# A change to a kernel

A Trainium2 kernel in Tile for eight cores. Each change is traced through the code before it is run; then its result is given, and at the end why.

## The inputs

From the reference program:

~~~python
kernel_name = 'mk_sandwich_d1_jaxref_r4_922294'
~~~

The reference program's inputs, by name, type and shape, before any split over the cores:

~~~text
L0_attn_x: bfloat16 [4, 2048, 256]
L0_attn_w_q: bfloat16 [256, 256]
L0_attn_w_k: bfloat16 [256, 256]
L0_attn_w_v: bfloat16 [256, 256]
L0_attn_w_o: bfloat16 [256, 256]
L0_attn_b_o: bfloat16 [256]
L0_ffn_gate_w: bfloat16 [8, 256]
L0_ffn_gate_b: bfloat16 [8]
L0_ffn_w1: bfloat16 [8, 512, 256]
L0_ffn_b1: bfloat16 [8, 512]
L0_ffn_w3: bfloat16 [8, 512, 256]
L0_ffn_b3: bfloat16 [8, 512]
L0_ffn_w2: bfloat16 [8, 256, 256]
L0_ffn_b2: bfloat16 [8, 256]
L0_ffn_sw1: bfloat16 [512, 256]
L0_ffn_sb1: bfloat16 [512]
L0_ffn_sw3: bfloat16 [512, 256]
L0_ffn_sb3: bfloat16 [512]
L0_ffn_sw2: bfloat16 [256, 256]
L0_ffn_sb2: bfloat16 [256]
~~~

## The kernel

This version passes the check below.

~~~python
from collections import deque
import numpy as np
import concourse.bass as bass
import concourse.tile as tile
from concourse import mybir
from concourse.kernels.custom_comms.mesh import tile_mesh_allgather_device
F32 = mybir.dt.float32
BF = mybir.dt.bfloat16
I32 = mybir.dt.int32
AF = mybir.ActivationFunctionType
OP = mybir.AluOpType
AX = mybir.AxisListType
D = 256
S = 2048
NQ = 1024
NE = 8
BIG = 3.0e38
ALL = [list(range(8))]
def input_shard_spec():
    e = ("core_a", "core_b", "hbm")
    return {
        "L0_attn_x": (("core_a", "core_b"), None, None),
        "L0_ffn_w1": (e, None, None),
        "L0_ffn_w3": (e, None, None),
        "L0_ffn_w2": (e, None, None),
        "L0_ffn_sw1": (e, None),
        "L0_ffn_sw3": (e, None),
        "L0_ffn_sw2": (e, None),
        "L0_ffn_b1": (e, None),
        "L0_ffn_b3": (e, None),
        "L0_ffn_sb1": (e,),
        "L0_ffn_sb3": (e,),
    }
def _key_tok(kt, c):
    p = np.arange(128)
    i = 64 * kt + (p % 64)
    return 2 * i + np.where(p < 64, c, 1 - c)
def _masks():
    m = np.zeros((2, 128, 192), np.float32)
    for c in range(2):
        k = _key_tok(2, c)[:, None]
        t = 2 * (128 + np.arange(64))[None, :] + c
        m[c, :, 0:64] = np.where(k <= t, BIG, 0.0)
        k = _key_tok(1, c)[:, None]
        t = 2 * np.arange(128)[None, :] + c
        m[c, :, 64:192] = np.where((k <= t) | ((k < 196) & (t < 196)), BIG, 0.0)
    return m
def _consts():
    c = np.zeros((128, 257), np.float32)
    c[:, 0:128] = np.eye(128)
    for j in range(4):
        c[32 * j + 16, 128 + 32 * j:128 + 32 * j + 32] = 1.0
        c[32 * j + 16, 256] = 1.0
    return c
def kernel(tc, ins, outs):
    nc = tc.nc
    nc_v, nc_s, nc_t, nc_g = nc.vector, nc.scalar, nc.tensor, nc.gpsimd
    x_in = ins["L0_attn_x"]
    out = outs[0]
    pid = nc.partition_id()
    par = pid % 2
    opar = 1 - par
    mask_d = nc.inline_tensor(_masks(), name="mask_c")
    const_d = nc.inline_tensor(_consts(), name="const_c")
    with tc.sbuf_pool(name="w", bufs=1) as wp, tc.sbuf_pool(name="mo", bufs=2) as mp, \
            tc.psum_pool(name="sc", bufs=2) as scp, tc.psum_pool(name="hp", bufs=2) as hp, \
            tc.psum_pool(name="yp", bufs=1) as yp, tc.psum_pool(name="vp", bufs=1) as vp, \
            tc.sbuf_pool(name="pp", bufs=10) as ppool:
        tmpc = tc.sbuf_pool(name="tmp", bufs=1)
        tp = tmpc.__enter__()
        xk = wp.tile([128, 16, D], BF, name="xk")
        xv = x_in[0].rearrange("(k i two) d -> two i k d", i=64, two=2)
        def load_x(a):
            nc.sync.dma_start(xk[0:64, a:a + 4, :], xv[bass.ds(par, 1), :, a:a + 4, :].rearrange("o i k d -> (o i) k d"))
            nc.sync.dma_start(xk[64:128, a:a + 4, :], xv[bass.ds(opar, 1), :, a:a + 4, :].rearrange("o i k d -> (o i) k d"))
        cst = wp.tile([128, 257], BF, name="cst")
        nc_g.dma_start(cst[:], const_d[:, :])
        load_x(0)
        wn = tp.tile([128, 4, 2, D], BF, name="wn")
        for n, k in enumerate(("w_q", "w_k", "w_v", "w_o")):
            nc.scalar.dma_start(wn[:, n], ins["L0_attn_" + k].rearrange("(a p) d -> p a d", p=128))
        en = tp.tile([128, 2, 4, D], BF, name="en")
        bcol = tp.tile([128, 2, 4, 1], BF, name="bcol")
        e2 = tp.tile([128, 2, D], BF, name="e2")
        sn = tp.tile([64, 2, D], BF, name="sn")
        scol = tp.tile([64, 2, 1], BF, name="scol")
        s2 = tp.tile([32, D], BF, name="s2")
        for n in range(2):
            k = ("1", "3")[n]
            ev_ = ins["L0_ffn_w" + k][0].rearrange("(a p two) d -> two p a d", p=128, two=2)
            bv_ = ins["L0_ffn_b" + k][0].rearrange("(a p two) -> two p a", p=128, two=2)
            sv = ins["L0_ffn_sw" + k].rearrange("(p two) d -> two p d", two=2)
            sb_ = ins["L0_ffn_sb" + k].rearrange("(p two) -> two p", two=2)
            for q in range(2):
                nc.scalar.dma_start(en[:, n, 2 * q:2 * q + 2], ev_[q])
                nc.sync.dma_start(bcol[:, n, 2 * q:2 * q + 2], bv_[q][:, :, None])
                nc.scalar.dma_start(sn[32 * q:32 * q + 32, n], sv[q])
                nc.sync.dma_start(scol[32 * q:32 * q + 32, n], sb_[q][:, None])
        nc.scalar.dma_start(e2[:], ins["L0_ffn_w2"][0].rearrange("(a p) f -> p a f", p=128))
        nc.scalar.dma_start(s2[:], ins["L0_ffn_sw2"][:, :])
        for a in range(4, 16, 4):
            load_x(a)
        xo = wp.tile([128, 8, D], BF, name="xo")
        xq = x_in[0].rearrange("(k i two) d -> two i k d", i=128, two=2)
        nc.sync.dma_start(xo[:], xq[bass.ds(par, 1)].rearrange("o i k d -> (o i) k d"))
        kone = wp.tile([128, 1], F32, name="kone")
        nc_v.tensor_copy(kone[:], cst[:, 256:257])
        msk = wp.tile([128, 192], BF, name="msk")
        nc_g.dma_start(msk[:], mask_d[bass.ds(par, 1), :, :].rearrange("o p f -> (o p) f"))
        ident = cst[:, 0:128]
        sel = cst[:, 128:256]
        gn = tp.tile([8, D], BF, name="gn")
        nc_g.dma_start(gn[:], ins["L0_ffn_gate_w"][:, :])
        gb = wp.tile([128, 8], F32, name="gb")
        nc_g.dma_start(gb[:], ins["L0_ffn_gate_b"][None, :].to_broadcast([128, 8]))
        b2n = wp.tile([9, D], BF, name="b2n")
        nc_g.dma_start(b2n[0:8], ins["L0_ffn_b2"][:, :])
        nc_g.dma_start(b2n[8:9], ins["L0_ffn_sb2"][None, :])
        def hb(shape, dt, name):
            return hp.tile(shape, dt, name=name, tag="h")
        def big(shape, dt, name):
            return scp.tile(shape, dt, name=name, tag="sc")
        ev = [0]
        def evac(o, i, bias=None):
            ev[0] += 1
            if ev[0] % 2 == 0:
                if bias is None:
                    nc_s.copy(o, i)
                else:
                    nc_s.activation(o, i, AF.Identity, bias=bias)
            else:
                if bias is None:
                    nc_v.tensor_copy(o, i)
                else:
                    nc_v.tensor_scalar(o, i, bias, None, OP.add)
        def rstd(v, n, tagp):
            ve = mp.tile([128, n], F32, name=tagp + "ve")
            y = mp.tile([128, n], F32, name=tagp + "y")
            t = mp.tile([128, n], F32, name=tagp + "t")
            nc_v.tensor_scalar(ve[:], v, 1e-5, None, OP.add)
            nc_v.tensor_scalar(y[:].bitcast(I32), ve[:].bitcast(I32), 1, None, OP.logical_shift_right)
            nc_v.tensor_scalar(y[:].bitcast(I32), y[:].bitcast(I32), -1.0, 1597463007.0, OP.mult, OP.add)
            for _ in range(3):
                nc_v.scalar_tensor_tensor(t[:], y[:], -0.5, y[:], OP.mult, OP.mult)
                nc_v.tensor_tensor(t[:], t[:], ve[:], OP.mult)
                nc_v.scalar_tensor_tensor(y[:], t[:], 1.5, y[:], OP.add, OP.mult)
            return y
        def stats(srcs, tagp):
            n = len(srcs)
            bs = mp.tile([128, n, 6], F32, name=tagp + "bs")
            mv = mp.tile([128, n, 2], F32, name=tagp + "mv")
            for i, s_ in enumerate(srcs):
                nc_v.bn_stats(bs[:, i, :], s_)
                nc_v.bn_aggr(mv[:, i, :], bs[:, i, :])
            return mv, rstd(mv[:, :, 1], n, tagp)
        wqk = wp.tile([128, 2, 2, 512], BF, name="wqk")
        nc_g.memset(wqk[:], 0.0)
        wv = wp.tile([128, 2, D], BF, name="wv")
        wo = wp.tile([128, 4, D], BF, name="wo")
        won = tp.tile([128, 2, 16, 32], BF, name="won")
        nc_g.memset(won[:], 0.0)
        KT = wp.tile([128, 4, S], BF, name="KT")
        QT = wp.tile([128, 4, NQ], BF, name="QT")
        V = wp.tile([128, 16, 16, 32], BF, name="V")
        nc_g.memset(V[:, :, :, 16:32], 0.0)
        nc_g.memset(V[:, :, :, 16:17], 1.0)
        def prep_attn():
            for n in (1, 0, 2):
                ps = big([128, 2, 2, 128], BF, "wtp")
                for dk in range(2):
                    for a in range(2):
                        nc_t.transpose(ps[:, dk, a, :], wn[:, n, a, 128 * dk:128 * dk + 128], ident)
                if n < 2:
                    for dk in range(2):
                        evac(wqk[:, n, dk].rearrange("p (h m) -> p h m", m=32)[:, :, 0:16],
                             ps[:, dk].rearrange("p a (h m) -> p (a h) m", m=16))
                else:
                    evac(wv[:].rearrange("p a f -> p (a f)"), ps[:].rearrange("p k a f -> p (k a f)"))
        def prep_wo():
            nc_v.tensor_copy(won[:, :, :, 0:16], wn[:, 3].rearrange("p a (h m) -> p a h m", m=16))
            for b in range(2):
                ps = hb([128, 2, 2, 128], BF, "wtp2")
                for g in range(2):
                    for a in range(2):
                        nc_t.transpose(ps[:, g, a, :], won[:, a].rearrange("p h m -> p (h m)")[:, 128 * (2 * b + g):128 * (2 * b + g) + 128], ident)
                evac(wo[:, 2 * b:2 * b + 2].rearrange("p g o -> p (g o)"), ps[:].rearrange("p g a o -> p (g a o)"))
            nc.sync.dma_start(wo[16:17, 0, :], ins["L0_attn_b_o"][None, :])
        def stage(a):
            ps_ = big if a == 0 else hb
            mv, rs = stats([xk[:, 4 * a + i, :] for i in range(4)], "l1")
            yield
            xl = mp.tile([128, 4, D], BF, name="xl")
            for i in range(4):
                eng = nc_v if a == 0 or i % 2 else nc_g
                eng.tensor_scalar(xl[:, i], xk[:, 4 * a + i], mv[:, i, 0:1], rs[:, i:i + 1], OP.subtract, OP.mult)
            yield
            xT = mp.tile([128, 2, 512], BF, name="xT")
            ps = ps_([128, 2, 4, 128], BF, "xtp")
            for i in range(4):
                for dk in range(2):
                    nc_t.transpose(ps[:, dk, i, :], xl[:, i, 128 * dk:128 * dk + 128], ident)
            for dk in range(2):
                evac(xT[:, dk], ps[:, dk].rearrange("p u f -> p (u f)"))
            yield
            c0 = 512 * a
            xq_ = [xT[:, dk].rearrange("p (k f) -> p k f", f=128)[:, :, 0:64] for dk in range(2)]
            for g in range(4):
                ps = ps_([128, 512], F32, "kps")
                for dk in range(2):
                    nc_t.matmul(ps[:], wqk[:, 1, dk, 128 * g:128 * g + 128], xT[:, dk], start=dk == 0, stop=dk == 1)
                evac(KT[:, g, c0:c0 + 512], ps[:], kone[:, 0:1])
                if g % 2:
                    yield
            for g in range(0, 4, 2):
                ps = ps_([128, 2, 256], F32, "qps")
                for w in range(2):
                    for dk in range(2):
                        nc_t.matmul(ps[:, w], wqk[:, 0, dk, 128 * (g + w):128 * (g + w) + 128], xq_[dk], start=dk == 0, stop=dk == 1)
                evac(QT[:, g:g + 2, 256 * a:256 * a + 256], ps[:])
            yield
            for u in range(0, 4, 2):
                ps = ps_([128, 2, D], F32, "vps")
                for w in range(2):
                    for dk in range(2):
                        nc_t.matmul(ps[:, w], xT[:, dk, 128 * (u + w):128 * (u + w) + 128], wv[:, dk], start=dk == 0, stop=dk == 1)
                evac(V[:, 4 * a + u:4 * a + u + 2, :, 0:16], ps[:].rearrange("p w (h m) -> p w h m", m=16))
            yield
        WC = 2880
        mine = tp.tile([128, WC], BF, name="mine")
        wall = wp.tile([128, 8, WC], BF, name="wall")
        wsh = wp.tile([128, 2, 2, 2, 256], BF, name="wsh")
        gT = wp.tile([128, 2, 8], BF, name="gT")
        def prep_experts():
            ec0 = tp.tile([128, 2, 4], F32, name="ec0")
            nc_v.tensor_copy(ec0[:], en[:, :, :, 0])
            for n in range(2):
                for t in range(4):
                    nc_v.tensor_scalar(en[:, n, t], en[:, n, t], ec0[:, n, t:t + 1], None, OP.subtract)
            nc_v.tensor_copy(en[:, :, :, 0:1], bcol[:])
            sc0 = tp.tile([64, 2], F32, name="sc0")
            nc_v.tensor_copy(sc0[:], sn[:, :, 0])
            for n in range(2):
                nc_v.tensor_scalar(sn[:, n], sn[:, n], sc0[:, n:n + 1], None, OP.subtract)
            nc_v.tensor_copy(sn[:, :, 0:1], scol[:])
            for n in range(2):
                for dk in range(2):
                    ps = hb([128, 4, 128], BF, "etp")
                    for t in range(4):
                        nc_t.transpose(ps[:, t], en[:, n, t, 128 * dk:128 * dk + 128], ident)
                    evac(mine[:, 1024 * n + 512 * dk:1024 * n + 512 * dk + 512], ps[:].rearrange("p t f -> p (t f)"))
            ps = hb([128, 2, 2, 128], BF, "etp2")
            for fk in range(2):
                for a in range(2):
                    nc_t.transpose(ps[:, fk, a], e2[:, a, 128 * fk:128 * fk + 128], ident)
            evac(mine[:, 2048:2560], ps[:].rearrange("p k a f -> p (k a f)"))
            ps = hb([128, 320], BF, "etp3")
            for n in range(2):
                for dk in range(2):
                    o_ = 128 * n + 64 * dk
                    nc_t.transpose(ps[:, o_:o_ + 64], sn[:, n, 128 * dk:128 * dk + 128], ident[0:64, 0:64])
            for fk in range(2):
                nc_t.transpose(ps[:, 256 + 32 * fk:256 + 32 * fk + 32], s2[:, 128 * fk:128 * fk + 128], ident[0:32, 0:32])
            evac(mine[:, 2560:2880], ps[:])
            tile_mesh_allgather_device(tc, wall[:], mine[:], "R p f -> S p R f", replica_groups=ALL)
        def prep_rest():
            ps = hb([128, 2, 8], BF, "gtp")
            for dk in range(2):
                nc_t.transpose(ps[:, dk], gn[:, 128 * dk:128 * dk + 128], ident[0:8, 0:8])
            nc_v.tensor_copy(gT[:], ps[:])
            for n in range(2):
                for dk in range(2):
                    for q in range(2):
                        o_ = 2560 + 128 * n + 64 * dk + 32 * q
                        nc_g.tensor_copy(wsh[:, n, dk, q].rearrange("p (r f) -> p r f", f=32), wall[:, :, o_:o_ + 32])
        def w13(e, n, dk, par_, half):
            if e < 8:
                o_ = 1024 * n + 512 * dk + 256 * par_ + 128 * half
                return wall[:, e, o_:o_ + 128]
            return wsh[:, n, dk, par_, 128 * half:128 * half + 128]
        def w2(e, fk):
            if e < 8:
                return wall[:, e, 2048 + 256 * fk:2048 + 256 * fk + 256]
            return wall[:, :, 2816 + 32 * fk:2816 + 32 * fk + 32]
        outt = wp.tile([128, 8, D], BF, name="outt")
        cw_d = nc.dram_tensor("cw_d", [4, 8, 256], BF)
        def ffn(c, ctx):
            q0, nq, T = 256 * c, 256, 2
            tail = c == 3
            at = hb([128, T, D], F32, "at")
            for t in range(T):
                for hg in range(4):
                    nc_t.matmul(at[:, t], ctx[hg][:, 128 * t:128 * t + 128], wo[:, hg], start=hg == 0, stop=hg == 3)
            mv, rs = stats([at[:, t] for t in range(T)], "l2")
            x1 = mp.tile([128, T, D], F32, name="x1")
            for t in range(T):
                nc_v.tensor_scalar(x1[:, t], at[:, t], mv[:, t, 0:1], rs[:, t:t + 1], OP.subtract, OP.mult)
            yield
            (nc_v if tail else nc_g).tensor_tensor(x1[:], x1[:], xo[:, q0 // 128:q0 // 128 + T], OP.add)
            yield
            mv, rs = stats([x1[:, t] for t in range(T)], "l3")
            xt = mp.tile([128, T, D], BF, name="xt")
            for t in range(T):
                (nc_v if tail else nc_g).tensor_scalar(xt[:, t], x1[:, t], mv[:, t, 0:1], rs[:, t:t + 1], OP.subtract, OP.mult)
            yield
            xtT = mp.tile([128, 2, nq], BF, name="xtT")
            ps = hb([128, 2, T, 128], BF, "xtps")
            for t in range(T):
                for dk in range(2):
                    nc_t.transpose(ps[:, dk, t], xt[:, t, 128 * dk:128 * dk + 128], ident)
            nc_v.tensor_copy(xtT[:].rearrange("p k f -> p (k f)"), ps[:].rearrange("p k t f -> p (k t f)"))
            yield
            lg = hb([128, T, 8], F32, "lg")
            for t in range(T):
                for dk in range(2):
                    nc_t.matmul(lg[:, t], xtT[:, dk, 128 * t:128 * t + 128], gT[:, dk], start=dk == 0, stop=dk == 1)
            nc_v.memset(xtT[0:1, 0, :], 1.0)
            mx = mp.tile([128, T, 1], F32, name="mx")
            pr = mp.tile([128, T, 8], F32, name="pr")
            bi = mp.tile([128, T, 8], F32, name="bi")
            m8 = mp.tile([128, T, 8], F32, name="m8")
            su = mp.tile([128, T, 1], F32, name="su")
            cwb = mp.tile([128, T, 9], BF, name="cwb")
            nc_g.memset(cwb[:, :, 8:9], 1.0)
            nc_v.tensor_reduce(out=mx[:, :, 0], in_=lg[:], axis=AX.X, op=OP.max)
            nc_v.tensor_tensor(pr[:], lg[:], mx[:].to_broadcast([128, T, 8]), OP.subtract)
            nc_s.activation(pr[:], pr[:], AF.Exp)
            nc_v.tensor_reduce(out=su[:, :, 0], in_=pr[:], axis=AX.X, op=OP.add)
            nc_v.reciprocal(su[:], su[:])
            nc_v.tensor_tensor(pr[:], pr[:], su[:].to_broadcast([128, T, 8]), OP.mult)
            nc_v.tensor_tensor(bi[:], pr[:], gb[:, None, :].to_broadcast([128, T, 8]), OP.add)
            for t in range(T):
                nc_v.max(m8[:, t], bi[:, t])
            nc_v.tensor_tensor(bi[:], bi[:], m8[:, :, 1:2].to_broadcast([128, T, 8]), OP.is_ge)
            nc_v.tensor_tensor(cwb[:, :, 0:8], bi[:], pr[:], OP.mult)
            yield
            cwT = mp.tile([9, nq], BF, name="cwT")
            ps = hb([9, T, 128], BF, "cwt")
            for t in range(T):
                nc_t.transpose(ps[:, t], cwb[:, t], ident)
            nc_v.tensor_copy(cwT[:], ps[:].rearrange("p t f -> p (t f)"))
            cwB = mp.tile([128, 8, nq], BF, name="cwB")
            nc.sync.dma_start(cw_d[c], cwT[0:8, :])
            nc.sync.dma_start(cwB[:], cw_d[c:c + 1].to_broadcast([128, 8, nq]))
            yield
            y = yp.tile([128, T, D], F32, name="y", tag="y")
            for t in range(T):
                nc_t.matmul(y[:, t], cwT[:, 128 * t:128 * t + 128], b2n[:], start=t == 0, stop=False)
            def down(e, a_, last):
                for t in range(T):
                    for fk in range(2):
                        nc_t.matmul(y[:, t], a_[:, fk, 128 * t:128 * t + 128], w2(e, fk), start=False, stop=last and fk == 1 and t == 1)
            prev = None
            for e in (8, 0, 1, 2, 3, 4, 5, 6, 7):
                pe = mp.tile([128, 2, 2, nq], BF, name="pe")
                for half in range(2):
                    h3 = hb([128, 2, nq], F32, "h3")
                    for q in range(2):
                        for dk in range(2):
                            nc_t.matmul(h3[:, q], w13(e, 1, dk, q, half), xtT[:, dk], start=dk == 0, stop=dk == 1)
                    h1 = hb([128, 2, nq], F32, "h1")
                    for q in range(2):
                        for dk in range(2):
                            nc_t.matmul(h1[:, q], w13(e, 0, dk, q, half), xtT[:, dk], start=dk == 0, stop=dk == 1)
                    hs = mp.tile([128, 2, nq], BF, name="hs")
                    nc_s.copy(hs[:], h3[:])
                    nc_v.tensor_tensor(pe[:, :, half], h1[:], hs[:], OP.mult)
                    if half == 0 and prev is not None:
                        down(*prev, False)
                    if half == 0:
                        yield
                nc_v.tensor_scalar(pe[:], pe[:], 7.0, None, OP.min)
                th = mp.tile([128, 2, nq], BF, name="th")
                nc_s.activation(th[:], pe[:, 0], AF.Tanh, scale=0.851)
                nc_v.tensor_scalar(pe[:, 1], pe[:, 1], -7.0, 1.0, OP.max, OP.add)
                nc_g.tensor_tensor(pe[:, 0], pe[:, 0], pe[:, 1], OP.mult)
                if e < 8:
                    nc_v.tensor_scalar(th[:], th[:], 1.0, 0.5, OP.add, OP.mult)
                    nc_g.tensor_tensor(th[:], th[:], cwB[:, e:e + 1, :].to_broadcast([128, 2, nq]), OP.mult)
                else:
                    nc_v.tensor_scalar(th[:], th[:], 1.0, 0.5, OP.add, OP.mult)
                aa = mp.tile([128, 2, nq], BF, name="aa")
                nc_v.tensor_tensor(aa[:], th[:], pe[:, 0], OP.mult)
                prev = (e, aa)
                yield
            down(*prev, True)
            mv, rs = stats([y[:, t] for t in range(T)], "l4")
            ln = mp.tile([128, T, D], F32, name="ln")
            for t in range(T):
                nc_v.tensor_scalar(ln[:, t], y[:, t], mv[:, t, 0:1], rs[:, t:t + 1], OP.subtract, OP.mult)
            (nc_v if tail else nc_g).tensor_tensor(outt[:, q0 // 128:q0 // 128 + T], ln[:], x1[:], OP.add)
            yield
        FFN_STEPS = 6 + 18 + 1
        slots = []
        for c in range(4):
            slots.append((c, None, [(hg, 4 * c + 2, 128, 128, 128 * hg) for hg in range(4)]))
            if c == 0:
                slots.append((c, None, [(hg, 3, 192, 64, 64 * hg) for hg in range(4)]))
            for hg in range(4):
                for k in range(2 * c):
                    slots.append((c, hg, [(hg, 2 * k, 0, 256, 0), (hg, 2 * k + 1, 0, 256, 256)]))
                if c == 0:
                    slots.append((c, hg, [(hg, 0, 0, 256, 0), (hg, 1, 0, 256, 256)]))
                else:
                    slots.append((c, hg, [(hg, 4 * c, 0, 256, 256), (hg, 4 * c + 3, 192, 64, 0), (hg, 4 * c + 1, 64, 192, 64)]))
        def mtt(ap, m):
            nc_v.tensor_tensor(ap, ap, m, OP.min)
        def mask(P, c, hg, blocks):
            if hg is None:
                w_ = blocks[0][3]
                for b in range(2):
                    v = P[:, b, 0:4 * w_].rearrange("p (g f) -> p g f", f=w_)[:, :, 0:64]
                    mtt(v, msk[:, None, 0:64].to_broadcast([128, 4, 64]))
            elif c == 0:
                mtt(P[:, :, 256:384], msk[:, None, 64:192].to_broadcast([128, 2, 128]))
            elif blocks[0][1] == 4 * c:
                mtt(P[:, :, 256:320], msk[:, None, 0:64].to_broadcast([128, 2, 64]))
                mtt(P[:, 0, 0:128].rearrange("p (g f) -> p g f", f=64), msk[:, None, 0:64].to_broadcast([128, 2, 64]))
                mtt(P[:, 1, 0:128].rearrange("p (g f) -> p g f", f=64), msk[:, None, 0:64].to_broadcast([128, 2, 64]))
        pvt = [None]
        ctxs = {}
        edge = {}
        def pv(c, hg, blocks, Ps):
            todo = [(b_, Ps) for b_ in blocks]
            first = blocks[0][1] == 0
            last = c == 0 or blocks[0][1] == 4 * c
            if first:
                pvt[0] = vp.tile([128, 2, 256], F32, name="pv", tag="pv")
            if last:
                todo += [(b_, P_) for b_, P_ in edge[c] if b_[0] == hg]
            t = pvt[0]
            for n, ((_, kt, lo, w_, off), P_) in enumerate(todo):
                for j in range(4):
                    nc_t.matmul(t[32 * j:32 * j + 32, 0, lo:256], V[:, kt, 4 * hg + j, :], P_[j // 2][:, j % 2, off:off + w_],
                                start=kt == 0, stop=last and n == len(todo) - 1)
            if last:
                cs = mp.tile([128, 256], BF, name="cs")
                nc_v.tensor_copy(cs[:], t[:, 0])
                nc_t.matmul(t[:, 1], sel, cs[:], start=True, stop=True)
                rc = mp.tile([128, 256], F32, name="rc")
                nc_v.reciprocal(rc[:], t[:, 1])
                cn = mp.tile([128, 256], BF, name=f"cn{hg}")
                (nc_v if c == 3 and hg == 3 else nc_g).tensor_tensor(cn[:], cs[:], rc[:], OP.mult)
                ctxs.setdefault(c, []).append(cn)
                if hg == 3:
                    bgq.append(ffn(c, ctxs[c]))
        bgq = deque()
        def bg(n):
            while n > 0 and bgq:
                if next(bgq[0], StopIteration) is StopIteration:
                    bgq.popleft()
                else:
                    n -= 1
        prep_attn()
        s0 = stage(0)
        next(s0)
        next(s0)
        next(s0)
        prep_experts()
        for _ in s0:
            pass
        prep_wo()
        pend = []
        st = None
        nper = {c: sum(1 for s_ in slots if s_[0] == c) for c in range(4)}
        credit, cur = 0.0, -1
        rate = FFN_STEPS * 3 / (nper[1] + nper[2] + nper[3])
        for c, hg, blocks in slots:
            if c != cur:
                cur = c
                if st is not None:
                    for _ in st:
                        pass
                    st = None
                if c < 3:
                    st = stage(c + 1)
                    qrate = 7.0 / (nper[c] - 2)
                    qcredit = 0.0
                if c == 1:
                    prep_rest()
            Ps = []
            wid = sum(b_[3] for b_ in blocks)
            for h2 in range(2):
                sc = big([128, 2, 512], F32, "sc")
                P = ppool.tile([128, 2, 512], BF, name="P" if hg is not None else "PL", bufs=8 if hg is not None else 4)
                Ps.append(P)
                for g, kt, lo, w_, off in blocks:
                    for b in range(2):
                        j = 2 * h2 + b
                        nc_t.matmul(sc[:, b, off:off + w_], KT[32 * j:32 * j + 32, g, 128 * kt:128 * kt + 128],
                                    QT[32 * j:32 * j + 32, g, 256 * c + lo:256 * c + 256], start=True, stop=True)
                nc_s.activation(P[:, :, 0:wid], sc[:, :, 0:wid], AF.Exp, scale=0.25)
                mask(P, c, hg, blocks)
            if hg is None:
                edge.setdefault(c, []).extend((b_, Ps) for b_ in blocks)
            else:
                pend.append((c, hg, blocks, Ps))
            if len(pend) >= 3:
                for p_ in pend[:2]:
                    pv(*p_)
                pend = pend[2:]
            qcredit += qrate
            while qcredit >= 1 and st is not None:
                qcredit -= 1
                if next(st, StopIteration) is StopIteration:
                    st = None
            if c > 0:
                credit += rate
                k = int(credit)
                credit -= k
                bg(k)
        for p_ in pend:
            pv(*p_)
        bg(1000)
        od = nc.dram_tensor("od", [128, 8 * D], BF)
        ga = nc.dram_tensor("ga", [8, 128, 8 * D], BF)
        nc.sync.dma_start(od[:, :], outt[:].rearrange("p k d -> p (k d)"))
        tile_mesh_allgather_device(tc, ga[:, :, :], od[:, :], replica_groups=ALL)
        with tc.If(pid == 0):
            for r in range(8):
                ov = out[r // 2].rearrange("(k p two) d -> two p k d", p=128, two=2)[r % 2]
                (nc.sync if r % 2 == 0 else nc.scalar).dma_start(ov, ga[r].rearrange("p (k d) -> p k d", d=D))
        tmpc.__exit__(None, None, None)
~~~

## The check

Each version is built for the chip and then run in the instruction-level simulator with its race detector on. The run must end, and the outputs must be finite and agree with the reference within bounds. A version can fail by a data race, a semaphore race, a deadlock, NaN or inf, wrong values, a read of memory that it has not written, or a refusal by the build. The simulator fills memory that was never written with NaN and refuses most reads of bytes that still belong to an earlier tile. Tile gives a tile its slot at its first write; tiles of one tag take their slots in the order in which the code first writes them, while other ready work may be reordered; a deadlock over slots is found when the kernel is built.

## Change 1, to the kernel above

~~~diff
--- before.py
+++ after.py
@@ -64,8 +64,7 @@
     const_d = nc.inline_tensor(_consts(), name="const_c")
     with tc.sbuf_pool(name="w", bufs=1) as wp, tc.sbuf_pool(name="mo", bufs=2) as mp, \
             tc.psum_pool(name="sc", bufs=2) as scp, tc.psum_pool(name="hp", bufs=2) as hp, \
-            tc.psum_pool(name="yp", bufs=1) as yp, tc.psum_pool(name="vp", bufs=1) as vp, \
-            tc.sbuf_pool(name="pp", bufs=10) as ppool:
+            tc.psum_pool(name="yp", bufs=1) as yp, tc.psum_pool(name="vp", bufs=1) as vp:
         tmpc = tc.sbuf_pool(name="tmp", bufs=1)
         tp = tmpc.__enter__()
         xk = wp.tile([128, 16, D], BF, name="xk")
@@ -109,7 +108,7 @@
         nc_g.dma_start(msk[:], mask_d[bass.ds(par, 1), :, :].rearrange("o p f -> (o p) f"))
         ident = cst[:, 0:128]
         sel = cst[:, 128:256]
-        gn = tp.tile([8, D], BF, name="gn")
+        gn = wp.tile([8, D], BF, name="gn")
         nc_g.dma_start(gn[:], ins["L0_ffn_gate_w"][:, :])
         gb = wp.tile([128, 8], F32, name="gb")
         nc_g.dma_start(gb[:], ins["L0_ffn_gate_b"][None, :].to_broadcast([128, 8]))
@@ -286,6 +285,8 @@
         def ffn(c, ctx):
             q0, nq, T = 256 * c, 256, 2
             tail = c == 3
+            if not tail:
+                yield
             at = hb([128, T, D], F32, "at")
             for t in range(T):
                 for hg in range(4):
@@ -351,20 +352,23 @@
                         nc_t.matmul(y[:, t], a_[:, fk, 128 * t:128 * t + 128], w2(e, fk), start=False, stop=last and fk == 1 and t == 1)
             prev = None
             for e in (8, 0, 1, 2, 3, 4, 5, 6, 7):
-                pe = mp.tile([128, 2, 2, nq], BF, name="pe")
+                pe = mp.tile([128, 2, 2, nq], BF, name="pe", bufs=3)
                 for half in range(2):
-                    h3 = hb([128, 2, nq], F32, "h3")
+                    if tail and (e + half) % 3 != 0:
+                        hh = big([128, 2, 2, nq], F32, "hh")
+                        h3, h1 = hh[:, 0], hh[:, 1]
+                    else:
+                        h3, h1 = hb([128, 2, nq], F32, "h3")[:], hb([128, 2, nq], F32, "h1")[:]
                     for q in range(2):
                         for dk in range(2):
                             nc_t.matmul(h3[:, q], w13(e, 1, dk, q, half), xtT[:, dk], start=dk == 0, stop=dk == 1)
-                    h1 = hb([128, 2, nq], F32, "h1")
                     for q in range(2):
                         for dk in range(2):
                             nc_t.matmul(h1[:, q], w13(e, 0, dk, q, half), xtT[:, dk], start=dk == 0, stop=dk == 1)
                     hs = mp.tile([128, 2, nq], BF, name="hs")
-                    nc_s.copy(hs[:], h3[:])
-                    nc_v.tensor_tensor(pe[:, :, half], h1[:], hs[:], OP.mult)
-                    if half == 0 and prev is not None:
+                    nc_s.copy(hs[:], h3)
+                    nc_v.tensor_tensor(pe[:, :, half], h1, hs[:], OP.mult)
+                    if half == 1 and prev is not None:
                         down(*prev, False)
                     if half == 0:
                         yield
@@ -378,9 +382,11 @@
                     nc_g.tensor_tensor(th[:], th[:], cwB[:, e:e + 1, :].to_broadcast([128, 2, nq]), OP.mult)
                 else:
                     nc_v.tensor_scalar(th[:], th[:], 1.0, 0.5, OP.add, OP.mult)
-                aa = mp.tile([128, 2, nq], BF, name="aa")
+                aa = mp.tile([128, 2, nq], BF, name="aa", bufs=3)
                 nc_v.tensor_tensor(aa[:], th[:], pe[:, 0], OP.mult)
                 prev = (e, aa)
+                yield
+            if not tail:
                 yield
             down(*prev, True)
             mv, rs = stats([y[:, t] for t in range(T)], "l4")
@@ -389,7 +395,7 @@
                 nc_v.tensor_scalar(ln[:, t], y[:, t], mv[:, t, 0:1], rs[:, t:t + 1], OP.subtract, OP.mult)
             (nc_v if tail else nc_g).tensor_tensor(outt[:, q0 // 128:q0 // 128 + T], ln[:], x1[:], OP.add)
             yield
-        FFN_STEPS = 6 + 18 + 1
+        FFN_STEPS = 7 + 18 + 2
         slots = []
         for c in range(4):
             slots.append((c, None, [(hg, 4 * c + 2, 128, 128, 128 * hg) for hg in range(4)]))
@@ -424,20 +430,26 @@
             first = blocks[0][1] == 0
             last = c == 0 or blocks[0][1] == 4 * c
             if first:
-                pvt[0] = vp.tile([128, 2, 256], F32, name="pv", tag="pv")
+                pvt[0] = vp.tile([128, 256], F32, name="pv", tag="pv")
             if last:
                 todo += [(b_, P_) for b_, P_ in edge[c] if b_[0] == hg]
             t = pvt[0]
             for n, ((_, kt, lo, w_, off), P_) in enumerate(todo):
                 for j in range(4):
-                    nc_t.matmul(t[32 * j:32 * j + 32, 0, lo:256], V[:, kt, 4 * hg + j, :], P_[j // 2][:, j % 2, off:off + w_],
+                    nc_t.matmul(t[32 * j:32 * j + 32, lo:256], V[:, kt, 4 * hg + j, :], P_[j // 2][:, j % 2, off:off + w_],
                                 start=kt == 0, stop=last and n == len(todo) - 1)
             if last:
                 cs = mp.tile([128, 256], BF, name="cs")
-                nc_v.tensor_copy(cs[:], t[:, 0])
-                nc_t.matmul(t[:, 1], sel, cs[:], start=True, stop=True)
+                nc_v.tensor_copy(cs[:], t[:])
+                late.append((c, hg, cs))
+        late = []
+        def norm():
+            while late:
+                c, hg, cs = late.pop(0)
+                sb = hb([128, 256], F32, "sb")
+                nc_t.matmul(sb[:], sel, cs[:], start=True, stop=True)
                 rc = mp.tile([128, 256], F32, name="rc")
-                nc_v.reciprocal(rc[:], t[:, 1])
+                nc_v.reciprocal(rc[:], sb[:])
                 cn = mp.tile([128, 256], BF, name=f"cn{hg}")
                 (nc_v if c == 3 and hg == 3 else nc_g).tensor_tensor(cn[:], cs[:], rc[:], OP.mult)
                 ctxs.setdefault(c, []).append(cn)
@@ -459,6 +471,11 @@
         for _ in s0:
             pass
         prep_wo()
+        tmpc.__exit__(None, None, None)
+        ppc = tc.sbuf_pool(name="pp", bufs=8, reuse_waits="tile")
+        ppool = ppc.__enter__()
+        man = tc.manual_schedule(engines={mybir.EngineType.PE})
+        man.__enter__()
         pend = []
         st = None
         nper = {c: sum(1 for s_ in slots if s_[0] == c) for c in range(4)}
@@ -481,7 +498,7 @@
             wid = sum(b_[3] for b_ in blocks)
             for h2 in range(2):
                 sc = big([128, 2, 512], F32, "sc")
-                P = ppool.tile([128, 2, 512], BF, name="P" if hg is not None else "PL", bufs=8 if hg is not None else 4)
+                P = ppool.tile([128, 2, 512], BF, name="P" if hg is not None else "PL", bufs=8 if hg is not None else 6)
                 Ps.append(P)
                 for g, kt, lo, w_, off in blocks:
                     for b in range(2):
@@ -494,10 +511,9 @@
                 edge.setdefault(c, []).extend((b_, Ps) for b_ in blocks)
             else:
                 pend.append((c, hg, blocks, Ps))
+            norm()
             if len(pend) >= 3:
-                for p_ in pend[:2]:
-                    pv(*p_)
-                pend = pend[2:]
+                pv(*pend.pop(0))
             qcredit += qrate
             while qcredit >= 1 and st is not None:
                 qcredit -= 1
@@ -509,8 +525,11 @@
                 credit -= k
                 bg(k)
         for p_ in pend:
+            norm()
             pv(*p_)
+        norm()
         bg(1000)
+        man.__exit__(None, None, None)
         od = nc.dram_tensor("od", [128, 8 * D], BF)
         ga = nc.dram_tensor("ga", [8, 128, 8 * D], BF)
         nc.sync.dma_start(od[:, :], outt[:].rearrange("p k d -> p (k d)"))
@@ -519,4 +538,4 @@
             for r in range(8):
                 ov = out[r // 2].rearrange("(k p two) d -> two p k d", p=128, two=2)[r % 2]
                 (nc.sync if r % 2 == 0 else nc.scalar).dma_start(ov, ga[r].rearrange("p (k d) -> p k d", d=D))
-        tmpc.__exit__(None, None, None)
+        ppc.__exit__(None, None, None)
~~~

### Trace

1. The hunks in order.
- Pool header: `ppool` (bufs=10) leaves the `with`.
- `gn` moves from `tp` to `wp` (512 B per partition).
- `ffn` gains a first `yield` when not tail.
- Expert loop: `pe` gets 3 buffers. In the tail some h3/h1 pairs become one `hh` tile of tag "sc". `h1` is allocated earlier, and `down` moves to half 1.
- `aa` gets 3 buffers, and there is an extra `yield` before the last `down`. `FFN_STEPS` becomes 27.
- `pv` tile becomes [128,256]. Normalisation moves to `norm()` through the list `late`, with `sb` in tag "h".
- `tmpc` exits after `prep_wo()`; `pp` opens there with `reuse_waits="tile"`; a manual schedule on PE opens.
- "PL" gets 6 buffers. `norm()` runs per slot, and one `pv` is popped instead of two.
- The tail loop adds `norm()`; the closing exits change.

2. PSUM space. Tag "sc" is [128,2,512] fp32, 4 KiB: 2 banks × 2 = 4. Tag "h" is at most 2 KiB: 2 banks. y takes 1 and pv, now 1 KiB, pads to 1. The total is 8 of 8. `hh` is 2·2·256·4 = 4096 B and fits "sc"; `hh[:, 0]` is exactly the first bank and `hh[:, 1]` the second, so each matmul stays inside one bank.

3. SBUF space. Before, pp held 12 × 2048 = 24 KiB beside about 18.6 KiB of tmp. After, pp is 14 × 2048 = 28 KiB over the closed tmp. Growth is 512 (gn) + 2048 (pe) + 1024 (aa), so the total shrinks by roughly 11 KiB.

4. Is any `tp` tile read after its pool closes? `wn`, `won`: `prep_attn`, `prep_wo`. `en`, `bcol`, `e2`, `sn`, `scol`, `s2`, `mine`, `ec0`, `sc0`: `prep_experts`. All are called before the exit. `prep_rest` at c==1 reads `gn`, `wall`, `ident`, and all three are in `wp`. Stages 1 to 3 read `xk`, `wqk`, `wv`, also `wp`. Nothing dangles by name.

5. Can a P write land on `mine` while the gather still sends it? The new pool occupies closed space, and ACT's first P writes could come before the gather's DMAs finish. `reuse_waits="tile"` asks for waits on the old tiles, and the gather is an accessor of `mine[:]` traced through Tile. Its body is not printed. The gather's input does not depend on later PE work, so the wait cannot close a cycle with the manual order. On the printed lines this is ordered, though the detail lies in a helper left out.

6. PE now runs in program order, so does every slot release come earlier in the code than the reuse? P: `pend` holds at most 2 entries before a slot (4 tiles), plus 2 makes 6, under 8.

PL: c=0 makes 4 and c=1 makes 2 at its first slot. Pops: c=0 hg0 goes at the hg2 slot and hg1 at the hg3 slot; hg2 and hg3 go at indices 1 and 2 of c=1. So all four c=0 PL tiles are still live at index 0 of c=1. Four buffers would wait on a later PE instruction; `bufs=... else 6` holds 4 + 2. At c=2 index 0 two tiles are wanted, and c=0's are released by then. c=3 takes c=0's other two. That suspicion closes.

7. `late` and `cs`. `norm()` precedes `pv` in each slot, so `late` never exceeds one entry; `cs` and `rc` with 2 buffers suffice. At the end `pend` has 2 entries: norm, pv, norm, pv, then the final `norm()`. hg 3 of c=3 is thus normalised before `bg(1000)`, and its `bgq.append` happens in that norm. `late` and `bgq` are closure names assigned before the first call.

8. `cn{hg}` has 2 buffers, so c+2 needs the `at` matmuls of ffn(c) to precede. nper is 6, 13, 21, 29; the rate is 81/63 = 1.286. ffn(0) is queued at index 3 of c=1, so its ten remaining slots give about 13 steps. Steps of a non-tail ffn: 1 + 6 + 18 + 2 = 27, matching the constant. ffn(0) ends near index 11 of c=2, but its `at` ran in c=1. cn0 of c=2 is written at index 8 of c=2, later. ffn(1) begins near index 11 of c=2, before any cn of c=3. ffn(2) begins near index 11 of c=3, and no c=4 exists. No wait points forward.

9. Tag "h" has 2 slots; does a live tile cross a yield or a `norm()`? `at` is read by stats and x1 before the yield. xtps, lg, cwt are evacuated before theirs. h3 and h1 are consumed by `nc_s.copy(hs[:], h3)` and the pe product before `yield`. `sb` is read by the reciprocal in norm. Stage tiles are evacuated in place. Each release needs only DVE or ACT work whose inputs come from earlier PE instructions.

10. Experts. aa(e) is read by `down` at half 1 of the next expert, before that expert's aa is written: at most 2 live of 3. pe dies at the aa product. In the tail e=8 half 0 gives 8%3=2, so `hh`; half 1 gives 9%3=0, so "h"; e=0 half 0 gives "h"; e=7 half 1 gives 8%3=2, `hh`. All score tiles are earlier in the code by then. Indexing `h3[:, q]` works on an AP of [128,2,256] in both branches. The last `down(*prev, True)` still follows the loop, so all nine experts are added once.

11. Accumulation bits. The Trainium skill's PSUM page says that a first matmul clears the bits of the whole bank on the quadrants written. For y, t=0 starts and t=1 relies on clear bits; code order on PE keeps t=0 first, and every later add has start=False. For pv, kt=0 has lo=0 and starts all 256 columns of each quadrant j; it is first in `todo` of the opening slot. The old selection matmul with start=True in that bank has moved to `sb`, which starts alone in its own tile.

12. Collisions. The PSUM page makes same-bank access by two engines an error and forbids different row tiles writing one bank together. In the scores, j = 2·h2+b: row tile b of each pair has its own bank, and a slot returns only after the exp. `hh` puts h3 and h1 in separate banks, so ACT reading one does not meet PE filling the other. pv's four j are column tiles with full rows, which that page permits. Tile serialises other same-bank pairs.

13. Operands. The reciprocal reads PSUM and writes SBUF on DVE. `cn` on GpSimd reads cs and rc, both SBUF. `sel` and `cs` are both bf16. Pool exits stay last-in first-out: tmpc, then pp, with `man` closed inside pp.

14. Weighing. The riskiest new access is the P write over `mine`, closed by Tile's wait for the gather's read of `mine`, as far as the print shows. Next is the fixed PE order over PL slots, closed by six buffers. No forward slot wait, lost read or bit error was found, so a pass is forecast, with the residue in slot cycles or the gather's hidden body.

Verdict before the run: it passes the check (chance of passing: 83 in 100).

### Result

The version passed the check.

## Why change 1 passed

A near version deadlocked:

~~~text
concourse.bass_interp.DeadlockException: Deadlock detected!
Tile cwb_3219 (needed by I-3220, InstMemset from kernel.py::325) is waiting for a slot of tag 'cwb' (without tag= or offset=, a tile's tag is its name) of pool 'mo' (bufs=2); all of that tag's slots are held by cwb_2154, cwb_989.
Tile PL_628 (needed by I-637, InstActivation from kernel.py::506) is waiting for a slot of tag 'PL' (without tag= or offset=, a tile's tag is its name) of pool 'pp' (bufs=4); all of that tag's slots are held by PL_374, PL_387, PL_425, PL_438.
[cut]
~~~

From that version to this one:

~~~diff
--- before.py
+++ after.py
@@ -65,6 +65,5 @@
     with tc.sbuf_pool(name="w", bufs=1) as wp, tc.sbuf_pool(name="mo", bufs=2) as mp, \
             tc.psum_pool(name="sc", bufs=2) as scp, tc.psum_pool(name="hp", bufs=2) as hp, \
-            tc.psum_pool(name="yp", bufs=1) as yp, tc.psum_pool(name="vp", bufs=1) as vp, \
-            tc.sbuf_pool(name="pp", bufs=10) as ppool:
+            tc.psum_pool(name="yp", bufs=1) as yp, tc.psum_pool(name="vp", bufs=1) as vp:
         tmpc = tc.sbuf_pool(name="tmp", bufs=1)
         tp = tmpc.__enter__()
@@ -110,5 +109,5 @@
         ident = cst[:, 0:128]
         sel = cst[:, 128:256]
-        gn = tp.tile([8, D], BF, name="gn")
+        gn = wp.tile([8, D], BF, name="gn")
         nc_g.dma_start(gn[:], ins["L0_ffn_gate_w"][:, :])
         gb = wp.tile([128, 8], F32, name="gb")
@@ -473,4 +472,7 @@
             pass
         prep_wo()
+        tmpc.__exit__(None, None, None)
+        ppc = tc.sbuf_pool(name="pp", bufs=8, reuse_waits="tile")
+        ppool = ppc.__enter__()
         man = tc.manual_schedule(engines={mybir.EngineType.PE})
         man.__enter__()
@@ -497,5 +499,5 @@
             for h2 in range(2):
                 sc = big([128, 2, 512], F32, "sc")
-                P = ppool.tile([128, 2, 512], BF, name="P" if hg is not None else "PL", bufs=8 if hg is not None else 4)
+                P = ppool.tile([128, 2, 512], BF, name="P" if hg is not None else "PL", bufs=8 if hg is not None else 6)
                 Ps.append(P)
                 for g, kt, lo, w_, off in blocks:
@@ -537,3 +539,3 @@
                 ov = out[r // 2].rearrange("(k p two) d -> two p k d", p=128, two=2)[r % 2]
                 (nc.sync if r % 2 == 0 else nc.scalar).dma_start(ov, ga[r].rearrange("p (k d) -> p k d", d=D))
-        tmpc.__exit__(None, None, None)
+        ppc.__exit__(None, None, None)
~~~

The riskiest place is the edge tile tag "PL" under a fixed PE order. For c=0, two `hg is None` slots make four PL tiles, and every `pv` of c=0 reads them through `edge[c]`. With `pv(*pend.pop(0))`, hg2 and hg3 of c=0 are popped only at indices 1 and 2 of c=1, while index 0 of c=1 asks for two more PL tiles.

`bufs=8 if hg is not None else 6` gives 4 + 2 slots, so no wait points forward. By index 0 of c=2 all c=0 pops are done.

The near version had 4. Its message shows `PL_628` waiting for tag 'PL' (bufs=4), held by `PL_374, PL_387, PL_425, PL_438`: by count, the c=0 tiles. That exp waits on `pv` matmuls which `manual_schedule` holds behind later score matmuls, and those need "sc" slots that the blocked exp must free. The `cwb_3219` line is likely a consequence: its holders wait for PE transposes behind the block.

The first kernel had 4 as well, and it popped hg2 and hg3 of c=0 together at index 1 of c=1, also after the edge slot at index 0; PE work was not fixed there, so ready `pv` matmuls could go first. The rule comes from the message and the code: under a fixed engine order, a slot's release must not lie behind work on that engine that waits for its reuse.

On a chip. No chip run of this version is shown, and a pass in the simulator leaves that open.

The trace in hindsight. The forecast was right. Step 6 decided it: it counted c=0's four PL tiles live at index 0 of c=1, said that four buffers would wait on a later PE instruction, and closed on six; the message confirms the first half. Step 3's "about 18.6 KiB" is low: the `tp` tiles sum to 19,132 bytes, about 18.7; the saving of roughly 11 KiB stands. Step 5 leaned on the unprinted gather body and on `reuse_waits="tile"`; the pass settles that doubt for the simulator only, and steps 8 and 9 on cn and tag "h" slots at the build.

To carry over. When a change fixes one engine's order and defers consumers, count for each tag the tiles still live at the next first write, at the boundary between outer iterations, and compare with `bufs`.
